# A change to a kernel

A Trainium2 kernel in raw Bass for eight cores. Each change is traced through the code before it is run; then its result is given, and at the end why.

## The inputs

The reference program's inputs, by name, type and shape, before any split over the cores:

~~~text
x: float32 [32, 512, 512]
cond_1024: float32 [32, 512]
mask_BxS_bk0: bool [32, 512]
L0_cond_ada_w: float32 [512, 1536]
L0_cond_ada_b: float32 [1536]
L0_cond_ssm_w1: float32 [512, 512]
L0_cond_ssm_b1: float32 [512]
L0_cond_ssm_w2: float32 [512, 512]
L0_cond_ssm_b2: float32 [512]
L0_cond_bwd_w1: float32 [512, 512]
L0_cond_bwd_b1: float32 [512]
L0_cond_bwd_w2: float32 [512, 512]
L0_cond_bwd_b2: float32 [512]
L0_cond_ffada_w: float32 [512, 1536]
L0_cond_ffada_b: float32 [1536]
L0_cond_ff_w1: float32 [512, 1024]
L0_cond_ff_b1: float32 [1024]
L0_cond_ff_w2: float32 [1024, 512]
L0_cond_ff_b2: float32 [512]
~~~

## The kernel

This version passes the check below. Parts that the changes do not touch are left out, as marked.

~~~python
from contextlib import ExitStack
import concourse.bass as bass
from concourse import mybir
F32 = mybir.dt.float32
BF16 = mybir.dt.bfloat16
F32R = mybir.dt.float32r
U32 = mybir.dt.uint32
I32 = mybir.dt.int32
ALU = mybir.AluOpType
ACT = mybir.ActivationFunctionType
AX = mybir.AxisListType
CORES = 8
P = 128
EPS = 1e-6
DMA = 16
CAP = 288
def build(nc, x, cond, mask, ada_w, ada_b, ssm_w1, ssm_b1, ssm_w2, ssm_b2, bwd_w1, bwd_b1, bwd_w2, bwd_b2,
          ffada_w, ffada_b, ff_w1, ff_b1, ff_w2, ff_b2, out):
    B, S, D = x.shape
    T = B * S
    C = T // P
    K = D // P
    J = 4
    W = J * P
    N = C // J
    LAST = N - 1
    PER = P // B
    HID = ff_w1.shape[1]
    M = HID // P
    HALF = M // 2
    G = 3
    SLOTS = G * P
    GROUP = [min(P, CAP - P * g) for g in range(G)]
    RING = 3
    NOT_MASKED = float(4 * T)
    TURN_AFTER = [2, 3, 4, 5]
    LATE_TURN_AFTER = [3, 4, 5, 6]
    GATE_AFTER, ADD_AFTER = [0, 2, 4, 5], [1, 3, 4, 6]
    assert HID == 2 * D and K == HALF == J and C == N * J and P % B == 0 and B * K == P and SLOTS - P < CAP <= SLOTS <= W
    ctx = ExitStack()
    with ctx:
        def sb(name, shape, dt=F32):
            return ctx.enter_context(nc.sbuf_tensor(name, shape, dt))
        def sem(name):
            return ctx.enter_context(nc.semaphore(name))
        w1_hi, w1_lo = sb("w1_hi", [P, K, HID], F32R), sb("w1_lo", [P, K, HID], F32R)
        w2_hi, w2_lo = sb("w2_hi", [P, M, D], F32R), sb("w2_lo", [P, M, D], F32R)
        with nc.sbuf_tensor("early", [P, 2 * K * D + P], F32) as first:
# ... lines 49 to 58 left out
        scaleT, shiftT = sb("scaleT", [P, K, B]), sb("shiftT", [P, K, B])
        with nc.sbuf_tensor("finding", [P, 3 * W], F32) as finding, nc.sbuf_tensor("exact", [P, W], F32R) as exact:
# ... lines 61 to 71 left out
        upto, before, ones = halves[:, 0:P], halves[:, P:2 * P], halves[:, 2 * P:3 * P]
        cond_sb, silu_sb = whole[0:B, 0, :], whole[0:B, 1, :]
        siluT, spread, pick = sb("siluT", [P, K, B]), sb("spread", [P, P]), sb("pick", [P, B])
        ident = sb("ident", [P, P])[:, :]
        one = sb("one", [P, 1])
        columns = sb("columns", [P, 2 * M + 2 * K])
        b1_b, b1_a = columns[:, 0:M], columns[:, M:2 * M]
        scale_col, shift_col = columns[:, 2 * M:2 * M + K], columns[:, 2 * M + K:2 * M + 2 * K]
# ... lines 80 to 93 left out
        ps_o = [ctx.enter_context(nc.psum_tensor(f"ps_o{j}", [P, 512], F32)) for j in range(J)]
        ps_h = [ctx.enter_context(nc.psum_tensor(f"ps_h{i}", [P, 512], F32)) for i in range(2)]
        ps_x = [ctx.enter_context(nc.psum_tensor(f"ps_x{i}", [P, 512], F32)) for i in range(2)]
        norm_d = nc.dram_tensor("norm_rows", [P * J, D], F32).ap()
        ssm_d = nc.dram_tensor("ssm_rows", [CAP, D], F32).ap()
        mid_d = nc.dram_tensor("mid_rows", [T, D], F32).ap()
# ... lines 100 to 114 left out
        consts_set, zeros_set, ident_ready, zeroed = (
            sem("consts_set"), sem("zeros_set"), sem("ident_ready"), sem("zeroed"))
        silu_done, cond_turned, siluT_ready, columns_turned, columns_ready = (
            sem("silu_done"), sem("cond_turned"), sem("siluT_ready"), sem("columns_turned"), sem("columns_ready"))
        first_done, kept, mods_done, tables_ready, gate_b2_ready, b2_summed = (
            sem("first_done"), sem("kept"), sem("mods_done"), sem("tables_ready"), sem("gate_b2_ready"),
            sem("b2_summed"))
# ... lines 122 to 134 left out
        pick_ready, spread_ready, parts_done, parts_ready = (
            sem("pick_ready"), sem("spread_ready"), sem("parts_done"), sem("parts_ready"))
# ... lines 137 to 158 left out
        def wait_alone(eng, semaphore, value):
            eng.wait_ge(semaphore, value)
            eng.sem_inc(waited, 1)
        def x_tile(t):
            return x_sb[:, J * (t % 2):J * (t % 2) + J, :]
        def outside(eng):
            eng.wait_ge(counts_ready, 1)
            return eng.value_load(counts[0:1, 0:1], min_val=0, max_val=T * T)
        def to_all(vec):
            return vec.rearrange("(o d) -> o d", o=1).to_broadcast([P, vec.shape[0]])
        def to_rows(vec):
            return vec.rearrange("(o d) -> o d", o=1).to_broadcast([B, vec.shape[0]])
        def third(w, c):
            return w.rearrange("(k p) (c n) -> c p k n", p=P, c=3)[c]
        def w1_cut(w, m):
            return w[:, :, P * m:P * m + P]
        def raw_w1(m):
            return raw[:, m // HALF, :, P * (m % HALF):P * (m % HALF) + P]
        def raw_w2(m):
            return raw[:, 2 + m // HALF, m % HALF, :]
        def ring_w1(ring, i):
            return ring[:, i % RING, :].rearrange("p (k n) -> p k n", k=K)
        def ring_raw(i):
            part = [3, 0, 1, 2][i // HALF]
            if i < M:
                return raw[:, part, :, P * (i % HALF):P * (i % HALF) + P]
            return raw[:, part, i % HALF, :]
# ... lines 186 to 190 left out
        def _(sp):
# ... lines 192 to 199 left out
            def w1_columns(w):
                return w.rearrange("(k p) n -> p k n", p=P)
            def w2_rows(w):
                return w.rearrange("(m p) n -> p m n", p=P)
# ... lines 204 to 209 left out
            def load_x(t):
                sp.dma_start(x_tile(t), x_cols[:, J * t:J * t + J, :]).then_inc(x_in[t - 1], DMA)
# ... lines 212 to 215 left out
            def load_third(i, w, c):
                sp.dma_start(thirds[i], third(w, c)).then_inc(third_in[i], DMA)
# ... lines 218 to 240 left out
            def store_out(t):
                sp.wait_ge(b.out_ready, J * t + J)
                sp.dma_start(out_cols[:, J * t:J * t + J, :], x_tile(t)).then_inc(out_stored[t], DMA)
# ... lines 244 to 262 left out
            def all_stored():
                sp.wait_ge(out_stored[2], DMA)
                sp.wait_ge(out_stored[LAST], DMA * (J - 1 + len(last_halves)))
            with sp.If(masked > CAP):
                all_stored()
                sp.sem_inc(again, 1)
                for r, (first, second) in enumerate((((ssm_w1, bwd_w1), (ssm_w2, bwd_w2)),
                                                     ((ff_w1[:, 0:D], ff_w1[:, D:HID]),
                                                      (ff_w2[0:D, :], ff_w2[D:HID, :])))):
                    if r:
                        sp.wait_ge(again_stored, DMA * N)
                    for i, w in enumerate((*first, *second)):
                        if r:
                            sp.wait_ge(again_lo, 2 * M)
                        sp.dma_start(raw[:, i, :, :], w1_columns(w) if i < 2 else w2_rows(w)).then_inc(again_raw, DMA)
                    for t in range(N):
                        s = N * r + t
                        if s:
                            sp.wait_ge(again_stored, DMA * s)
                        of = mid_cols if r else x_cols
                        sp.dma_start(x_tile(0), of[:, J * t:J * t + J, :]).then_inc(again_in, DMA)
                        sp.wait_ge(g_.out_ready, J * s + J)
                        to = out_cols if r else mid_cols
                        sp.dma_start(to[:, J * t:J * t + J, :], x_tile(0)).then_inc(again_stored, DMA)
                sp.wait_ge(again_stored, DMA * 2 * N)
            all_stored()
        @block.gpsimd
        def _(pool):
            def count_up(to, pattern, base, per_partition):
                nc.gpsimd.iota(to, pattern=pattern, base=base, channel_multiplier=per_partition,
                               allow_small_or_imprecise_dtypes=True).then_inc(consts_set, 1)
            nc.gpsimd.memset(ident, 0.0).then_inc(zeros_set, 1)
            nc.gpsimd.memset(minus_half[:, :], -0.5).then_inc(consts_set, 1)
            pool.wait_ge(zeros_set, 1)
            nc.gpsimd.affine_select(out=ident, in_=ident, compare_op=ALU.not_equal, fill=1.0, base=0,
                                    pattern=[[-1, P]], channel_multiplier=1).then_inc(ident_ready, 1)
            count_up(diff, [[1, P]], 0, -1)
            count_up(slot_no, [[1, SLOTS]], 0, 0)
            count_up(col_no[:, :], [[0, 1]], 0, 1)
            count_up(slot_of[:, :], [[P, G]], 0, 1)
            nc.gpsimd.memset(table_a[:, 0:3, :], 0.0).then_inc(zeroed, 1)
            nc.gpsimd.memset(gate_b, 0.0).then_inc(zeroed, 1)
            def power(pipe, t):
                for i, (first, end) in enumerate(((0, J - 1), (J - 1, J))):
                    pool.wait_ge(pipe.var_ready, 2 * t + i + 1)
                    nc.gpsimd.tensor_tensor(out=rstd[:, first:end], in0=var_eps[:, first:end],
                                            in1=minus_half[:, first:end], op=ALU.pow).then_inc(pipe.rstd_ready, 1)
            power(b, 0)
            for m in range(M):
                pool.wait_ge(w1_hi_ready, m + 1)
                nc.gpsimd.tensor_tensor(w1_cut(w1_lo, m), raw_w1(m), w1_cut(w1_hi, m).bitcast(F32), ALU.subtract
                                        ).then_inc(w1_lo_ready, 1)
            for m in range(M):
                pool.wait_ge(w2_hi_ready, m + 1)
                nc.gpsimd.tensor_tensor(w2_lo[:, m, :], raw_w2(m), w2_hi[:, m, :].bitcast(F32), ALU.subtract
                                        ).then_inc(w2_lo_ready, 1)
            pool.wait_ge(b2_in, 2 * DMA)
            pool.wait_ge(mods_done, 1)
            nc.gpsimd.tensor_tensor(b2_a, b2_a, gate_b2, ALU.add).then_inc(b2_summed, 1)
            power(b, 1)
            power(a, 0)
            wait_alone(pool, tok_ready, 1)
            wait_alone(pool, norm_stored, DMA)
            for g in range(G):
                nc.gpsimd.indirect_dma_start(
                    out=xc[0:GROUP[g], g, :], out_offset=None, in_=norm_d,
                    in_offset=bass.IndirectOffsetOnAxis(ap=tok_no[0:GROUP[g], g:g + 1], axis=0)
                ).then_inc(xc_in[g], DMA)
            power(b, 2)
            for i in range(2 * M):
                pool.wait_ge(ring_hi_ready, i + 1)
                if i < M:
                    to, cut = ring_w1(ring_lo, i), ring_w1(ring_hi, i)
                else:
                    to, cut = ring_lo[:, i % RING, :], ring_hi[:, i % RING, :]
                nc.gpsimd.tensor_tensor(to, ring_raw(i), cut.bitcast(F32), ALU.subtract).then_inc(ring_lo_ready, 1)
            nc.gpsimd.memset(over, 0.0).then_inc(over_zeroed, 1)
            wait_alone(pool, over_zeroed, 1)
            wait_alone(pool, over_ready, 1)
            wait_alone(pool, rows_stored, G * DMA)
            for j in range(J):
                nc.gpsimd.indirect_dma_start(
                    out=over[:, j, :], out_offset=None, in_=ssm_d[0:CAP, :],
                    in_offset=bass.IndirectOffsetOnAxis(ap=over_no[:, j:j + 1], axis=0),
                    bounds_check=CAP - 1, oob_is_err=False).then_inc(over_in[j], DMA)
            power(b, 3)
            masked = outside(pool)
            with pool.If(masked > CAP):
                for s in range(2 * N):
                    power(g_, s)
        @block.scalar
        def _(act):
            act.dma_start(cond_sb, cond).then_inc(cond_in, DMA)
            act.wait_ge(cond_in, DMA)
            nc.scalar.activation(silu_sb, cond_sb, ACT.Silu).then_inc(silu_done, 1)
            row = 0
            with nc.allow_non_contiguous_dma(reason="rows of 512 bytes"):
                for vec in (ff_b1, ssm_b1, bwd_b1, ffada_b[D:2 * D], ffada_b[0:D]):
                    n = vec.shape[0] // P
                    act.dma_start(biases[row:row + n, :], vec.rearrange("(m p) -> m p", p=P)).then_inc(columns_in, DMA)
                    row += n
            def load_table(func):
                act.wait_ge(consts_set, 1)
                nc.scalar.activation(spare[:, :], minus_half[:, 0:1], func)
            def cut(to, of):
                return nc.scalar.activation(to, of, ACT.Copy)
            def cut_w1(m):
                cut(w1_cut(w1_hi, m), raw_w1(m)).then_inc(w1_hi_ready, 1)
            def cut_w2(m):
                act.wait_ge(w2_in[m // HALF], DMA)
                cut(w2_hi[:, m, :], raw_w2(m)).then_inc(w2_hi_ready, 1)
            def cut_input(pipe, ready, t, banks=(0, 1, 0, 1), of=ps_x, width=W, chunks=range(K)):
                for k in chunks:
                    act.wait_ge(ready, K * t + k + 1)
                    cut(y_hi[:, k, 0:width], of[banks[k]][:, 0:width]).then_inc(pipe.y_hi_ready, 1)
            def cut_hidden(pipe, s, b1, func, width=W, between=lambda m: None):
                for m in range(M):
                    act.wait_ge(pipe.h_summed, M * s + m + 1)
                    if m >= 2:
                        act.wait_ge(pipe.h_lo_ready, M * s + m - 1)
                    summed = ps_h[m % 2][:, 0:width]
                    nc.scalar.activation(whole[:, m % 2, 0:width], summed, func, bias=b1[:, m:m + 1])
                    nc.scalar.activation(h_hi[:, m, 0:width], summed, func, bias=b1[:, m:m + 1]
                                         ).then_inc(pipe.h_hi_ready, 1)
                    between(m)
            load_table(ACT.Gelu_apprx_tanh)
            for i in range(2):
                act.wait_ge(parts_done, i + 1)
                for part in (slice(0, D // 2), slice(D // 2, D)):
                    cut(whole[:, i, part], ps_x[i][:, part]).then_inc(parts_ready, 1)
            act.wait_ge(w1_in[0], DMA)
            cut_w1(0)
            cut_input(b, b.shifted, 0, range(K), ps_o, W, (0,))
            cut_w1(1)
            cut_input(b, b.shifted, 0, range(K), ps_o, W, range(1, K))
            act.wait_ge(w1_in[1], DMA)
            cut_w1(2)
            cut_w1(3)
            act.wait_ge(columns_ready, 2)
            def cut_weights(m):
                for i in (2 * m, 2 * m + 1):
                    if i < HALF:
                        act.wait_ge(w1_in[2], DMA)
                        cut_w1(HALF + i)
                    elif i < HALF + M:
                        cut_w2(i - HALF)
            cut_hidden(b, 0, b1_b, ACT.Gelu_apprx_tanh, W, cut_weights)
            for i in range(4):
                act.wait_ge(mods_done, i + 1)
                if tables[i] is scale_a:
                    last = nc.scalar.activation(tables[i], third_banks[i][:, :], ACT.Identity, bias=one[:, 0:1])
                else:
                    last = cut(tables[i], third_banks[i][:, :])
                last.then_inc(tables_ready, 1)
            cut_input(b, b.shifted, 1)
            cut_hidden(b, 1, b1_b, ACT.Gelu_apprx_tanh)
            load_table(ACT.Gelu)
            def cut_ring(i):
                act.wait_ge(ssm_in[i // HALF], DMA)
                if i < RING:
                    act.wait_ge(tok_ready, 1)
                elif i - RING < M:
                    act.wait_ge(a.h_summed, i - RING + 1)
                else:
                    act.wait_ge(ring_used, i - RING - M + 1)
                to = ring_w1(ring_hi, i) if i < M else ring_hi[:, i % RING, :]
                cut(to, ring_raw(i)).then_inc(ring_hi_ready, 1)
            for i in range(RING):
                cut_ring(i)
            cut_input(a, a.x_turned, 0, (0, 1, 0, 1), ps_x, CAP)
            cut_hidden(a, 0, b1_a, ACT.Gelu, CAP, lambda m: cut_ring(m + RING))
            load_table(ACT.Gelu_apprx_tanh)
# ... lines 435 to 437 left out
            for k in range(K):
                act.wait_ge(b.shifted, K * 2 + k + 1)
                cut(y_hi[:, k, :], ps_x[k % 2][:, :]).then_inc(b.y_hi_ready, 1)
                if k < M - RING - 3:
                    cut_ring(M + RING + 3 + k)
            act.wait_ge(a.o_summed, 1)
            for f in range(K // 2):
                cut(xhat[:, f, 0:CAP], ps_o[f][:, 0:CAP]).then_inc(so_copied, 1)
            for t in (2, 3):
                cut_hidden(b, t, b1_b, ACT.Gelu_apprx_tanh)
                if t < LAST:
                    cut_input(b, b.shifted, t + 1)
            masked = outside(act)
            with act.If(masked > CAP):
                act.wait_ge(again, 1)
                for r in range(2):
                    act.wait_ge(again_raw, DMA * 4 * (r + 1))
                    if r:
                        act.wait_ge(again_stored, DMA * N)
                    for m in range(M):
                        cut(w1_cut(w1_hi, m), raw_w1(m)).then_inc(again_hi, 1)
                    for m in range(M):
                        cut(w2_hi[:, m, :], raw_w2(m)).then_inc(again_hi, 1)
                    for t in range(N):
# ... lines 462 to 465 left out
                        cut_hidden(g_, N * r + t, (b1_a, b1_b)[r], (ACT.Gelu, ACT.Gelu_apprx_tanh)[r])
                act.wait_ge(again_stored, DMA)
        @block.vector
        def _(dve):
            steps = [0]
            def link(ins):
                steps[0] += 1
                ins.then_inc(dve_step, 1)
                dve.wait_ge(dve_step, steps[0])
            nc.vector.memset(one[:, :], 1.0)
            nc.vector.memset(ones, 1.0)
            def measure(pipe, t, tokens, arrived=None):
                def variance(first, end):
                    dve.wait_ge(pipe.mean_done, J * t + end)
                    nc.vector.tensor_scalar(var_eps[:, first:end], mean_var[:, first:end, 1], EPS, None, ALU.add
                                            ).then_inc(pipe.var_ready, 1)
                for j in range(J + 1):
                    if j < J:
                        if arrived:
                            dve.wait_ge(arrived[j], DMA)
                        nc.vector.bn_stats(stats[:, j, :], tokens[:, j, :]).then_inc(pipe.stats_done, 1)
                    if j:
                        dve.wait_ge(pipe.stats_done, J * t + j)
                        nc.vector.bn_aggr(mean_var[:, j - 1, :], stats[:, j - 1, :]).then_inc(pipe.mean_done, 1)
                    if j == J - 1:
                        variance(0, j)
                    if j == J:
                        variance(j - 1, j)
            def scale(pipe, t, tokens, to, by, columns=range(J)):
                dve.wait_ge(pipe.mean_done, J * t + J)
                for j in columns:
                    nc.vector.scalar_tensor_tensor(out=to[:, j, :], in0=tokens[:, j, :], scalar=mean_var[:, j, 0:1],
                                                   in1=by, op0=ALU.subtract, op1=ALU.mult).then_inc(pipe.scaled, 1)
            def normal(pipe, t, to, plus):
                for j in range(J):
                    dve.wait_ge(pipe.rstd_ready, 2 * t + 1 + (j == J - 1))
                    dve.wait_ge(pipe.scaled, J * t + j + 1)
                    nc.vector.scalar_tensor_tensor(out=to[:, j, :], in0=to[:, j, :], scalar=rstd[:, j:j + 1],
                                                   in1=plus, op0=ALU.mult, op1=ALU.add).then_inc(pipe.xhat_ready, 1)
            def centre(pipe, t, tokens):
                dve.wait_ge(pipe.mean_done, J * t + J)
                for j in range(J):
                    dve.wait_ge(pipe.rstd_ready, 2 * t + 1 + (j == J - 1))
                    nc.vector.tensor_scalar(xhat[:, j, :], tokens[:, j, :], mean_var[:, j, 0:1], rstd[:, j:j + 1],
                                            ALU.subtract, ALU.mult).then_inc(pipe.xhat_ready, 1)
            def by_token(bank):
                return bank[:, :].rearrange("p (j b q) -> p j b q", j=J, b=B)
            def to_tokens(table):
                return table.rearrange("p (o b u) -> p o b u", o=1, u=1).to_broadcast([P, J, B, PER])
            def modulate(pipe, t, k, bank, by):
                dve.wait_ge(pipe.x_turned, K * t + k + 1)
                nc.vector.tensor_tensor(by_token(bank), by_token(bank), to_tokens(by), ALU.mult).then_inc(pipe.scaled, 1)
            def add_shift(pipe, t, k, bank, plus):
                dve.wait_ge(pipe.scaled, K * t + k + 1)
                nc.vector.tensor_tensor(by_token(bank), by_token(bank), to_tokens(plus), ALU.add).then_inc(pipe.shifted, 1)
            def chunk_input(pipe, t, k, between=lambda: None):
                modulate(pipe, t, k, ps_x[k % 2], scaleT[:, k, :])
                between()
                add_shift(pipe, t, k, ps_x[k % 2], shiftT[:, k, :])
            def low_input(pipe, t, banks=(0, 1, 0, 1), of=ps_x, width=W, chunks=range(K)):
                for k in chunks:
                    dve.wait_ge(pipe.y_hi_ready, K * t + k + 1)
                    nc.vector.tensor_tensor(y_lo[:, k, 0:width], of[banks[k]][:, 0:width],
                                            y_hi[:, k, 0:width].bitcast(F32), ALU.subtract
                                            ).then_inc(pipe.y_lo_ready, 1)
            def low_hidden(pipe, s, between=lambda m: None, width=W):
                for m in range(M):
                    dve.wait_ge(pipe.h_hi_ready, M * s + m + 1)
                    nc.vector.tensor_tensor(h_lo[:, m, 0:width], whole[:, m % 2, 0:width],
                                            h_hi[:, m, 0:width].bitcast(F32), ALU.subtract
                                            ).then_inc(pipe.h_lo_ready, 1)
                    between(m)
            def find_1():
                dve.wait_ge(mask_in, DMA)
                dve.wait_ge(consts_set, 5)
                nc.vector.tensor_copy(mask_bf[:, :], mask_u8[:, :]).then_inc(mask_ready, 1)
                link(nc.vector.tensor_copy(mask_f[:, :], mask_u8[:, :]))
                nc.vector.tensor_scalar(unmasked[:, :], mask_f[:, C - J:C], -NOT_MASKED, NOT_MASKED, ALU.mult, ALU.add)
                nc.vector.tensor_scalar(upto, diff, 0.0, None, ALU.is_ge).then_inc(mask_ready, 1)
                nc.vector.tensor_scalar(before, diff, 0.0, None, ALU.is_gt).then_inc(mask_ready, 1)
                with nc.allow_low_precision("counts up to 16 are exact"):
                    nc.vector.tensor_reduce(tallies[:, 0:1], mask_f[:, 0:C - J], AX.X, ALU.add)
                    nc.vector.tensor_reduce(tallies[:, 1:2], mask_f[:, C - J:C], AX.X, ALU.add).then_inc(mask_ready, 1)
            def find_2():
                dve.wait_ge(totals_ps, 1)
                nc.vector.tensor_copy(totals[:, :], ps_h[1][0:J, 0:P]).then_inc(totals_ready, 1)
                link(nc.vector.tensor_copy(col_total[:, :], ps_h[1][0:J, 0:1]))
                nc.vector.tensor_copy(last_count[:, :], ps_h[1][0:1, P + 1:P + 2])
                link(nc.vector.tensor_copy(other_count[:, :], ps_h[1][0:1, P:P + 1]))
                nc.vector.scalar_tensor_tensor(out=counts[0:1, 0:1], in0=other_count[:, :], scalar=float(T),
                                               in1=last_count[:, :], op0=ALU.mult, op1=ALU.add
                                               ).then_inc(counts_ready, 1)
            def find_3():
                dve.wait_ge(ranks_ps, 1)
                nc.vector.tensor_copy(finder[:, 0:P - 1], ps_h[1][0:J, 2 * P:3 * P - 1])
                link(nc.vector.tensor_copy(edges[:, 1:2], ps_h[1][0:J, 3 * P - 1:3 * P]))
                nc.vector.tensor_copy(finder[:, P - 1:P], col_no[:, :])
                nc.vector.tensor_tensor(edges[:, 0:1], edges[:, 1:2], col_total[:, :], ALU.subtract)
                link(nc.vector.tensor_scalar(in_col, slot_no, edges[:, 1:2], None, ALU.is_lt))
                nc.vector.scalar_tensor_tensor(out=col_hot, in0=slot_no, scalar=edges[:, 0:1], in1=in_col,
                                               op0=ALU.is_ge, op1=ALU.mult).then_inc(col_hot_ready, 1)
                nc.vector.tensor_tensor(over_no[:, :], ps_h[1][:, 3 * P:3 * P + J], unmasked[:, :], ALU.add
                                        ).then_inc(over_ready, 1)
            def find_4():
                dve.wait_ge(found_ps, 1)
                found = ps_x[0][:, 0:SLOTS].rearrange("p (g i) -> p g i", g=G)
                slots = slot_of[:, :].rearrange("p (g o) -> p g o", o=1)
                link(nc.vector.tensor_tensor(upto_slot, found[:, :, 0:P - 1], slots.to_broadcast([P, G, P - 1]),
                                             ALU.is_le))
                link(nc.vector.tensor_reduce(place[:, :], upto_slot, AX.X, ALU.add))
                nc.vector.scalar_tensor_tensor(out=tok_no[:, :], in0=place[:, :], scalar=float(J),
                                               in1=found[:, :, P - 1], op0=ALU.mult, op1=ALU.add
                                               ).then_inc(tok_ready, 1)
            find_1()
            dve.wait_ge(cond_turned, 1)
            nc.vector.tensor_copy(siluT[:, :, :], ps_h[0][:, 0:K * B].rearrange("p (k b) -> p k b", k=K)
                                  ).then_inc(siluT_ready, 1)
            find_2()
            dve.wait_ge(ident_ready, 1)
            for k in range(K):
                rows = slice(B * k, B * k + B)
                nc.vector.tensor_copy(pick[rows, :], ident[rows, rows]).then_inc(pick_ready, 1)
            measure(b, 0, x_tile(0), [x0_in[j // 2] for j in range(J)])
            centre(b, 0, x_tile(0))
            dve.wait_ge(columns_turned, 1)
            nc.vector.tensor_copy(columns[:, :], ps_h[0][:, 0:2 * M + 2 * K]).then_inc(columns_ready, 1)
            dve.wait_ge(columns_ready, 1)
            nc.vector.tensor_scalar(scale_col, scale_col, 1.0, None, ALU.add).then_inc(columns_ready, 1)
            find_3()
            def add_parts(i, bank, rows):
                nc.vector.tensor_tensor(whole[:, i % 2, :], bank[:, :], rows, ALU.add).then_inc(parts_ready, 1)
            def keep(i, table, bank, bias, first, end):
                dve.wait_ge(first_done, i + 1)
                bias = bias[:, first:end].rearrange("p (k o) -> p k o", o=1).to_broadcast([P, end - first, B])
                nc.vector.tensor_tensor(table[:, first:end, :], bias,
                                        bank[:, B * first:B * end].rearrange("p (k b) -> p k b", b=B), ALU.add
                                        ).then_inc(kept, 1)
                dve.wait_ge(kept, i + 1)
            dve.wait_ge(columns_ready, 2)
            keep(0, scaleT, ps_o[K - 1], scale_col, 0, K)
            for k in range(K - 1):
                modulate(b, 0, k, ps_o[k], scaleT[:, k, :])
            keep(1, shiftT, ps_h[1], shift_col, 0, 1)
            add_shift(b, 0, 0, ps_o[0], shiftT[:, 0, :])
            keep(2, shiftT, ps_x[1], shift_col, 1, K)
            add_shift(b, 0, 1, ps_o[1], shiftT[:, 1, :])
            modulate(b, 0, K - 1, ps_o[K - 1], scaleT[:, K - 1, :])
            for k in range(2, K):
                add_shift(b, 0, k, ps_o[k], shiftT[:, k, :])
            low_input(b, 0, range(K), ps_o)
            def between_0(m):
                if m == 1:
                    find_4()
                if m == 2:
                    for k in range(K):
                        rows = slice(B * k, B * k + B)
                        nc.vector.tensor_copy(
                            spread[rows, :].rearrange("p (b q) -> p b q", q=PER),
                            ident[rows, rows].rearrange("p (b o) -> p b o", o=1).to_broadcast([B, B, PER])
                        ).then_inc(spread_ready, 1)
            def based(t):
                nc.vector.tensor_tensor(x_tile(t), x_tile(t), table_b[:, 1:2, :].to_broadcast([P, J, D]), ALU.add
                                        ).then_inc(b.biased, 1)
            def gate_sub(t, j, summed, part=slice(0, D)):
                nc.vector.tensor_tensor(summed, summed, gate_b[:, part], ALU.mult).then_inc(b.gated, 1)
            def add_sub(t, j, summed, part=slice(0, D), more=0):
                dve.wait_ge(b.gated, J * t + j + 1 + more)
                to = x_tile(t)[:, j, part]
                nc.vector.tensor_tensor(to, summed, to, ALU.add).then_inc(b.out_ready, 1)
            def gate_tile(t):
                dve.wait_ge(b.biased, t + 1)
                dve.wait_ge(b.o_summed, t + 1)
                for j in range(J):
                    gate_sub(t, j, ps_o[j][:, :])
                for j in range(J):
                    add_sub(t, j, ps_o[j][:, :])
            low_hidden(b, 0, between_0)
            dve.wait_ge(rows_in, 4 * DMA)
            dve.wait_ge(b.h_lo_ready, M)
            for i in range(4):
                dve.wait_ge(parts_done, 3 + i)
                if i >= 2:
                    dve.wait_ge(mods_done, i - 1)
                add_parts(i, third_banks[i], tables[i])
            dve.wait_ge(x_in[0], DMA)
            measure(b, 1, x_tile(1))
            centre(b, 1, x_tile(1))
# ... lines 653 to 672 left out
            def between_1(m):
                if m == 0:
                    gate_sub(0, 0, ps_o[0][:, :])
                    gate_sub(0, 1, ps_o[1][:, :])
                    add_sub(0, 0, ps_o[0][:, :])
                if m == 1:
                    add_sub(0, 1, ps_o[1][:, :])
                    gate_sub(0, 2, ps_o[2][:, :])
                    gate_sub(0, 3, ps_o[3][:, :])
                if m == 2:
                    add_sub(0, 2, ps_o[2][:, :])
                    add_sub(0, 3, ps_o[3][:, :])
# ... lines 685 to 688 left out
            centre(b, 2, x_tile(2))
            low_input(a, 0, (0, 1, 0, 1), ps_x, CAP)
            dve.wait_ge(b.biased, 2)
            dve.wait_ge(b.o_summed, 2)
            def between_a(m):
                if m in GATE_AFTER:
                    gate_sub(1, GATE_AFTER.index(m), ps_o[GATE_AFTER.index(m)][:, :])
                if m in ADD_AFTER:
                    add_sub(1, ADD_AFTER.index(m), ps_o[ADD_AFTER.index(m)][:, :])
# ... lines 698 to 704 left out
            def ssm_row(g):
                n = GROUP[g]
                dve.wait_ge(so_turned, g + 1)
                nc.vector.tensor_tensor(ssm_rows[0:n, g, :], ps_o[g][0:n, :], b2_a[0:n, :], ALU.add
                                        ).then_inc(a.out_ready, 1)
            def gate_over(j):
                dve.wait_ge(over_in[j], DMA)
                nc.vector.tensor_tensor(over[:, j, :], over[:, j, :], gate_a, ALU.mult).then_inc(over_gated, 1)
            def add_over(j):
                dve.wait_ge(over_gated, j + 1)
                to = x_tile(3)[:, j, :]
                nc.vector.tensor_tensor(to, to, over[:, j, :], ALU.add).then_inc(x3_fixed, 1)
            def between_2(m):
                if m == 0:
# ... lines 719 to 755 left out
            with dve.If(masked > CAP):
                dve.wait_ge(again, 1)
                for r in range(2):
# ... lines 759 to 766 left out
                    for t in range(N):
# ... lines 768 to 781 left out
                        if r:
                            nc.vector.tensor_tensor(tokens, tokens, table_b[:, 1:2, :].to_broadcast([P, J, D]), ALU.add
                                                    ).then_inc(g_.biased, 1)
                            dve.wait_ge(g_.biased, J * N + t + 1)
                        dve.wait_ge(g_.o_summed, s + 1)
                        for j in range(J):
                            if r:
                                nc.vector.tensor_tensor(ps_o[j][:, :], ps_o[j][:, :], gate_b, ALU.mult
                                                        ).then_inc(g_.gated, 1)
                                dve.wait_ge(g_.gated, J * s + j + 1)
                                nc.vector.tensor_tensor(tokens[:, j, :], ps_o[j][:, :], tokens[:, j, :], ALU.add
                                                        ).then_inc(g_.out_ready, 1)
                            else:
                                nc.vector.tensor_tensor(ps_o[j][:, :], ps_o[j][:, :], b2_a, ALU.add
                                                        ).then_inc(g_.biased, 1)
                                dve.wait_ge(g_.biased, J * s + j + 1)
# ... lines 798 to 800 left out
                                nc.vector.scalar_tensor_tensor(
                                    out=tokens[:, j, :], in0=ps_o[j][:, :], scalar=mask_f[:, J * t + j:J * t + j + 1],
                                    in1=tokens[:, j, :], op0=ALU.mult, op1=ALU.add).then_inc(g_.out_ready, 1)
                dve.wait_ge(again_in, DMA)
        @block.tensor
        def _(pe):
            def idle_matmuls(n):
                for _ in range(n):
                    nc.tensor.matmul(ps_h[0][:, 0:P], ident, ident, start=True, stop=True)
            pe.wait_ge(ident_ready, 1)
            idle_matmuls(4)
            pe.wait_ge(silu_done, 1)
            for k in range(K):
                last = nc.tensor.transpose(ps_h[0][:, B * k:B * k + B], silu_sb[:, P * k:P * k + P], ident[0:B, 0:B])
            last.then_inc(cond_turned, 1)
            column = mask_bf[:, C - J:C]
            pe.wait_ge(mask_ready, 4)
            nc.tensor.matmul(ps_h[1][:, P:P + 2], ones, tallies[:, :], start=True, stop=True)
            nc.tensor.matmul(ps_h[1][0:J, 0:P], column, ones, start=True, stop=True).then_inc(totals_ps, 1)
            pe.wait_ge(siluT_ready, 1)
            pe.wait_ge(counts_ready, 1)
            nc.tensor.matmul(ps_h[1][0:J, 2 * P:3 * P], column, upto, start=True, stop=False)
            nc.tensor.matmul(ps_h[1][0:J, 2 * P:3 * P], before[0:J, 0:J], totals[:, :], start=False, stop=True)
            nc.tensor.matmul(ps_h[1][:, 3 * P:3 * P + J], before, column, start=True, stop=False)
            nc.tensor.matmul(ps_h[1][:, 3 * P:3 * P + J], totals[:, :], before[0:J, 0:J], start=False, stop=True
                             ).then_inc(ranks_ps, 1)
            idle_matmuls(10)
            def strips(to, of, arrived, meanwhile=0):
                for k in range(K):
                    if k == K // 2:
                        idle_matmuls(meanwhile)
                    if k % 2 == 0:
                        pe.wait_ge(arrived[k // 2], DMA)
                    last = nc.tensor.matmul(to[B * k:B * k + B, :], siluT[:, k, :], of[:, k, :], start=True, stop=True,
                                            tile_position=(0, B * k))
                last.then_inc(parts_done, 1)
            def spread_parts(i, to, part=slice(0, D)):
                return nc.tensor.matmul(to, spread[:, :], whole[:, i % 2, part], start=True, stop=True)
            def pick_parts(i, to, k):
                return nc.tensor.matmul(to[:, B * k:B * k + B], whole[:, i, P * k:P * k + P], pick[:, :],
                                        start=True, stop=True)
            def turn_first(k):
                for j in range(J):
                    last = nc.tensor.transpose(ps_o[k][:, P * j:P * j + P], xhat[:, j, P * k:P * k + P], ident)
                last.then_inc(b.x_turned, 1)
            strips(ps_x[0], early[:, 0, :, :], early_in[0:2], 3)
            pe.wait_ge(b.xhat_ready, J)
            turn_first(0)
            pe.wait_ge(columns_in, 5 * DMA)
            nc.tensor.transpose(ps_h[0][:, 0:2 * M + 2 * K], biases, ident[0:2 * M + 2 * K, 0:2 * M + 2 * K]
                                ).then_inc(columns_turned, 1)
            pe.wait_ge(pick_ready, K)
            for k in range(K):
                pe.wait_ge(parts_ready, 1 + k // 2)
                last = pick_parts(0, ps_o[K - 1], k)
            last.then_inc(first_done, 1)
            turn_first(1)
            strips(ps_x[1], early[:, 1, :, :], early_in[2:4])
            turn_first(2)
            pe.wait_ge(over_ready, 1)
            pe.wait_ge(parts_ready, 3)
            pick_parts(1, ps_h[1], 0).then_inc(first_done, 1)
            pe.wait_ge(parts_ready, 4)
            for k in range(1, K):
                last = pick_parts(1, ps_x[1], k)
            last.then_inc(first_done, 1)
            pe.wait_ge(kept, 1)
            turn_first(3)
            pe.wait_ge(columns_ready, 1)
            idle_matmuls(1)
            def turn_chunk(pipe, t, k):
                if k == 0:
                    pe.wait_ge(pipe.xhat_ready, J * t + J)
                if k >= 2:
                    pe.wait_ge(pipe.y_lo_ready, K * t + k - 1)
                for j in range(J):
                    last = nc.tensor.transpose(ps_x[k % 2][:, P * j:P * j + P], xhat[:, j, P * k:P * k + P], ident)
                last.then_inc(pipe.x_turned, 1)
            def turn_slots(k):
                if k >= 2:
                    pe.wait_ge(a.y_lo_ready, k - 1)
                for g in range(G):
                    n = GROUP[g]
                    if k == 0:
                        pe.wait_ge(xc_in[g], DMA)
                    last = nc.tensor.transpose(ps_x[k % 2][:, P * g:P * g + n], xc[0:n, g, P * k:P * k + P],
                                               ident[0:n, 0:n])
                last.then_inc(a.x_turned, 1)
            def first_steps():
                def product(m, k, w, y, **ends):
                    return nc.tensor.matmul(ps_h[m][:, :], w[:, k, P * m:P * m + P], y[:, k, :], **ends)
                for k in range(K):
                    pe.wait_ge(b.y_hi_ready, k + 1)
# ... lines 894 to 899 left out
                    if k == 0:
                        pe.wait_ge(kept, 3)
                        pe.wait_ge(w1_hi_ready, 2)
                    product(1, k, w1_hi, y_hi, start=(k == 0), stop=False)
# ... lines 904 to 906 left out
                for m in range(2):
# ... lines 908 to 911 left out
                    find_slots(m)
            def layer1(pipe, s, between=lambda m: None, steps=range(M)):
                for m in steps:
                    if m >= 2:
                        pe.wait_ge(pipe.h_hi_ready, M * s + m - 1)
                    if pipe is b and s == 0:
                        pe.wait_ge(w1_lo_ready, m + 1)
                    to, part = ps_h[m % 2][:, :], slice(P * m, P * m + P)
                    for k in range(K):
                        if m == 0:
# ... lines 922 to 929 left out
                    between(m)
            def add_products(j, m, to, part=slice(0, D)):
                hi, lo = h_hi[:, m, P * j:P * j + P], h_lo[:, m, P * j:P * j + P]
                nc.tensor.matmul(to, hi, w2_hi[:, m, part], start=(m == 0), stop=False)
                nc.tensor.matmul(to, hi, w2_lo[:, m, part], start=False, stop=False)
                return nc.tensor.matmul(to, lo, w2_hi[:, m, part], start=False, stop=(m == M - 1))
            def layer2(pipe, s, turn, turn_after=TURN_AFTER):
                for m in range(M):
                    if pipe is b and s == 0:
                        pe.wait_ge(w2_lo_ready, m + 1)
                    pe.wait_ge(pipe.h_lo_ready, M * s + m + 1)
                    for j in range(J):
                        last = add_products(j, m, ps_o[j][:, :])
                    if m == M - 1:
                        last.then_inc(pipe.o_summed, 1)
                    if m in turn_after:
                        turn(turn_after.index(m))
            def find_slots(m):
                if m == 1:
                    pe.wait_ge(col_hot_ready, 1)
                    for g in range(G):
                        last = nc.tensor.matmul(ps_x[0][:, P * g:P * g + P], col_hot[:, P * g:P * g + P], finder,
                                                start=True, stop=True)
                    last.then_inc(found_ps, 1)
            first_steps()
            layer1(b, 0, find_slots, range(2, M))
            def later_strips(i):
                strips(third_banks[i], thirds[i], (third_in[i], third_in[i]))
            def later_table(i):
                if i == 0:
                    pe.wait_ge(spread_ready, K)
                pe.wait_ge(parts_ready, 5 + i)
                spread_parts(i, third_banks[i][:, :]).then_inc(mods_done, 1)
            later_strips(0)
            later_strips(1)
            pe.wait_ge(tok_ready, 1)
            later_strips(2)
            later_table(0)
            later_strips(3)
            later_table(1)
            later_table(2)
            later_table(3)
            pe.wait_ge(tables_ready, 2)
            def turn_after_tables(k):
                if k == 0:
                    pe.wait_ge(tables_ready, 4)
                turn_chunk(b, 1, k)
            layer2(b, 0, turn_after_tables, LATE_TURN_AFTER)
            layer1(b, 1)
            pe.wait_ge(b.out_ready, J)
            layer2(b, 1, turn_slots)
            for m in range(M):
                if m >= 2:
                    pe.wait_ge(a.h_hi_ready, m - 1)
                pe.wait_ge(ring_lo_ready, m + 1)
                cut_hi, cut_lo = ring_w1(ring_hi, m), ring_w1(ring_lo, m)
                for k in range(K):
                    if m == 0:
                        pe.wait_ge(a.y_lo_ready, k + 1)
                    to, hi, lo = ps_h[m % 2][:, 0:CAP], y_hi[:, k, 0:CAP], y_lo[:, k, 0:CAP]
                    nc.tensor.matmul(to, cut_hi[:, k, :], hi, start=(k == 0), stop=False)
                    nc.tensor.matmul(to, cut_hi[:, k, :], lo, start=False, stop=False)
# ... lines 992 to 994 left out
            for m in range(M):
# ... lines 996 to 998 left out
                for f in range(K):
                    if m == 0 and f == K - 1:
                        pe.wait_ge(b.out_ready, 2 * J)
                    part = slice(P * f, P * f + P)
                    hi, lo, to = h_hi[:, m, 0:CAP], h_lo[:, m, 0:CAP], ps_o[f][:, 0:CAP]
                    nc.tensor.matmul(to, cut_hi[:, part], hi, start=(m == 0), stop=False)
# ... lines 1005 to 1009 left out
            def turn_ssm(m):
                if m == 0:
                    pe.wait_ge(so_copied, K)
                    for g in range(G):
                        n = GROUP[g]
                        for f in range(K):
                            last = nc.tensor.transpose(ps_o[g][0:n, P * f:P * f + P], xhat[:, f, P * g:P * g + n],
                                                       ident)
                        last.then_inc(so_turned, 1)
            layer1(b, 2, turn_ssm)
# ... lines 1020 to 1023 left out
            for j in range(J - 1):
# ... lines 1025 to 1028 left out
                last.then_inc(b.o_summed, 1)
            for bank, part in last_halves:
                for m in range(M):
                    last = add_products(J - 1, m, bank, part)
                last.then_inc(b.o_summed, 1)
            masked = outside(pe)
# ... lines 1035 to 1045 left out
WEIGHTS = ['L0_cond_ada_w', 'L0_cond_ada_b', 'L0_cond_ssm_w1', 'L0_cond_ssm_b1', 'L0_cond_ssm_w2', 'L0_cond_ssm_b2',
           'L0_cond_bwd_w1', 'L0_cond_bwd_b1', 'L0_cond_bwd_w2', 'L0_cond_bwd_b2', 'L0_cond_ffada_w',
           'L0_cond_ffada_b', 'L0_cond_ff_w1', 'L0_cond_ff_b1', 'L0_cond_ff_w2', 'L0_cond_ff_b2']
def kernel(**inputs):
# ... lines 1050 to 1053 left out
    rows, length, features = x.shape
# ... lines 1055 to 1057 left out
    def share(array, core):
        return np.ascontiguousarray(np.stack([array[b, (core + b) % CORES::CORES][order] for b in range(rows)]))
    same = {name: np.ascontiguousarray(np.asarray(inputs[name])) for name in ['cond_1024'] + WEIGHTS}
    maps = [dict(same, x=share(x, core), mask=share(mask, core)) for core in range(CORES)]
    nc = bacc.Bacc("TRN2", target_bir_lowering=False, num_devices=CORES)
    args = [nc.dram_tensor(f"in_{name}", maps[0][name].shape, mybir.dt.from_np(maps[0][name].dtype),
                           kind="ExternalInput").ap() for name in ['x', 'cond_1024', 'mask'] + WEIGHTS]
    args.append(nc.dram_tensor("out_0", (rows, length // CORES, features), F32, kind="ExternalOutput").ap())
# ... lines 1066 to 1069 left out
    for core in range(CORES):
# ... lines 1071 to 1074 left out
~~~

## The check

Each version is built for the chip and then run in the instruction-level simulator with its race detector on. The run must end, and the outputs must be finite and agree with the reference within bounds. A version can fail by a data race, a semaphore race, a deadlock, NaN or inf, wrong values, a read of memory that it has not written, or a refusal by the build. The simulator fills memory that was never written with NaN and refuses most reads of bytes that still belong to an earlier tile.

## Change 1, to the kernel above

~~~diff
--- before.py
+++ after.py
@@ -398,7 +398,7 @@
             act.wait_ge(w1_in[1], DMA)
             cut_w1(2)
             cut_w1(3)
-            act.wait_ge(columns_ready, 2)
+            act.wait_ge(columns_ready, 1)
             def cut_weights(m):
                 for i in (2 * m, 2 * m + 1):
                     if i < HALF:
@@ -582,32 +582,29 @@
                                   ).then_inc(siluT_ready, 1)
             find_2()
             dve.wait_ge(ident_ready, 1)
-            for k in range(K):
-                rows = slice(B * k, B * k + B)
-                nc.vector.tensor_copy(pick[rows, :], ident[rows, rows]).then_inc(pick_ready, 1)
+            nc.vector.tensor_reduce(pick[:, :], ident.rearrange("p (k b) -> p b k", k=K), AX.X, ALU.add
+                                    ).then_inc(pick_ready, 1)
             measure(b, 0, x_tile(0), [x0_in[j // 2] for j in range(J)])
             centre(b, 0, x_tile(0))
             dve.wait_ge(columns_turned, 1)
             nc.vector.tensor_copy(columns[:, :], ps_h[0][:, 0:2 * M + 2 * K]).then_inc(columns_ready, 1)
-            dve.wait_ge(columns_ready, 1)
-            nc.vector.tensor_scalar(scale_col, scale_col, 1.0, None, ALU.add).then_inc(columns_ready, 1)
             find_3()
             def add_parts(i, bank, rows):
                 nc.vector.tensor_tensor(whole[:, i % 2, :], bank[:, :], rows, ALU.add).then_inc(parts_ready, 1)
-            def keep(i, table, bank, bias, first, end):
+            def keep(i, table, bank, bias, plus, first, end):
                 dve.wait_ge(first_done, i + 1)
                 bias = bias[:, first:end].rearrange("p (k o) -> p k o", o=1).to_broadcast([P, end - first, B])
-                nc.vector.tensor_tensor(table[:, first:end, :], bias,
-                                        bank[:, B * first:B * end].rearrange("p (k b) -> p k b", b=B), ALU.add
-                                        ).then_inc(kept, 1)
+                nc.vector.scalar_tensor_tensor(out=table[:, first:end, :], in0=bias, scalar=plus,
+                                               in1=bank[:, B * first:B * end].rearrange("p (k b) -> p k b", b=B),
+                                               op0=ALU.add, op1=ALU.add).then_inc(kept, 1)
                 dve.wait_ge(kept, i + 1)
-            dve.wait_ge(columns_ready, 2)
-            keep(0, scaleT, ps_o[K - 1], scale_col, 0, K)
+            dve.wait_ge(columns_ready, 1)
+            keep(0, scaleT, ps_o[K - 1], scale_col, 1.0, 0, K)
             for k in range(K - 1):
                 modulate(b, 0, k, ps_o[k], scaleT[:, k, :])
-            keep(1, shiftT, ps_h[1], shift_col, 0, 1)
+            keep(1, shiftT, ps_h[1], shift_col, 0.0, 0, 1)
             add_shift(b, 0, 0, ps_o[0], shiftT[:, 0, :])
-            keep(2, shiftT, ps_x[1], shift_col, 1, K)
+            keep(2, shiftT, ps_x[1], shift_col, 0.0, 1, K)
             add_shift(b, 0, 1, ps_o[1], shiftT[:, 1, :])
             modulate(b, 0, K - 1, ps_o[K - 1], scaleT[:, K - 1, :])
             for k in range(2, K):
@@ -617,12 +614,10 @@
                 if m == 1:
                     find_4()
                 if m == 2:
-                    for k in range(K):
-                        rows = slice(B * k, B * k + B)
-                        nc.vector.tensor_copy(
-                            spread[rows, :].rearrange("p (b q) -> p b q", q=PER),
-                            ident[rows, rows].rearrange("p (b o) -> p b o", o=1).to_broadcast([B, B, PER])
-                        ).then_inc(spread_ready, 1)
+                    dve.wait_ge(pick_ready, 1)
+                    nc.vector.tensor_copy(spread[:, :].rearrange("p (b q) -> p b q", q=PER),
+                                          pick[:, :].rearrange("p (b o) -> p b o", o=1).to_broadcast([P, B, PER])
+                                          ).then_inc(spread_ready, 1)
             def based(t):
                 nc.vector.tensor_tensor(x_tile(t), x_tile(t), table_b[:, 1:2, :].to_broadcast([P, J, D]), ALU.add
                                         ).then_inc(b.biased, 1)
@@ -849,7 +844,7 @@
             pe.wait_ge(columns_in, 5 * DMA)
             nc.tensor.transpose(ps_h[0][:, 0:2 * M + 2 * K], biases, ident[0:2 * M + 2 * K, 0:2 * M + 2 * K]
                                 ).then_inc(columns_turned, 1)
-            pe.wait_ge(pick_ready, K)
+            pe.wait_ge(pick_ready, 1)
             for k in range(K):
                 pe.wait_ge(parts_ready, 1 + k // 2)
                 last = pick_parts(0, ps_o[K - 1], k)
@@ -957,7 +952,7 @@
                 strips(third_banks[i], thirds[i], (third_in[i], third_in[i]))
             def later_table(i):
                 if i == 0:
-                    pe.wait_ge(spread_ready, K)
+                    pe.wait_ge(spread_ready, 1)
                 pe.wait_ge(parts_ready, 5 + i)
                 spread_parts(i, third_banks[i][:, :]).then_inc(mods_done, 1)
             later_strips(0)
~~~

### Trace

1. Hunks in the diff's order.
- ACT: the wait before the first `cut_hidden` goes from `columns_ready` 2 to 1. It guards `b1_b` in `columns`.
- DVE: K copies into `pick` become one `tensor_reduce` of `ident`, with one increment of `pick_ready`.
- DVE: the in-place `scale_col` + 1, its wait and its increment are removed.
- DVE: `keep` gains `plus` and becomes `scalar_tensor_tensor`. It touches `scaleT`, `shiftT`, `ps_o[3]`, `ps_h[1]`, `ps_x[1]`, `first_done` and `kept`. The wait before the first `keep` becomes `columns_ready` 1.
- DVE, `between_0(2)`: K copies into `spread` become one copy from `pick`, behind a new wait on `pick_ready`, with one increment of `spread_ready`.
- PE: the wait on `pick_ready` goes from K to 1.
- PE: the wait on `spread_ready` goes from K to 1.

2. Shapes. `P = 128`. The calls of `turn_first` cover K chunks of 128. The assertions give `K == HALF == J = 4`, so D = 512, HID = 1024, M = 8. `B * K == P` gives B = 32 and `PER = P // B` = 4. `columns` is `[128, 2*8 + 2*4]` = `[128, 24]`.

3. Does the reduce give the same `pick`? The old loop set `pick[32k+r, b]` to `ident[32k+r, 32k+b]`, which is 1 when r = b. The new source is `ident.rearrange("p (k b) -> p b k", k=K)`, shape [128, 32, 4], whose element (p, b, k) is `ident[p, 32k+b]`.
- p = 0: b = 0, k = 0 gives 1, all else 0, so row 0 has a 1 at b = 0.
- p = 37: the only one is at column 37 = 32·1 + 5, so the 1 is at b = 5. The old loop at k = 1, r = 5 gives the same.
- p = 127: column 127 = 32·3 + 31, so b = 31.
Each sum has at most one 1, the rest zeros, exact in fp32. `AX.X` reduces the innermost dim (k), as `find_4` does with `upto_slot` into `place`. The output is `[128, 32]`, all of `pick`. Dim 0 is still the plain partition step, and the permuted dims stay within a partition. Source and destination are fp32, so this is no low-precision accumulation.

4. Is `ident` complete at that read? Pool clears it, waits for `zeros_set`, and runs `affine_select` with `.then_inc(ident_ready, 1)`. DVE has `dve.wait_ge(ident_ready, 1)` just before the reduce. No printed line writes `ident` afterwards. Closed by that wait.

5. `pick_ready` counts. There is now one increment, on the reduce. PE waits for 1 before `pick_parts(0, ps_o[K - 1], k)`, and the second set of `pick_parts` follows on the same queue. Old value K with one increment would have hung, but the printed wait changed. DVE's new wait for 1 is met long before `between_0(2)`. The only increment comes from one instruction, so no wait can be met by a different one.

6. Does `spread` match? Old: `spread[32k+r, 4b+q]` = `ident[32k+r, 32k+b]`. New: `spread[p, 4b+q]` = `pick[p, b]`. For p = 37, columns 20 to 23 are 1 in both. For p = 127, columns 124 to 127. The view is [128, 32, 4] on both sides and covers every byte of `spread`. PE waits for `spread_ready` 1 in `later_table(0)`, against one increment. Values and counts agree.

7. `pick` is now read later than before, after `find_4`. Could its bytes have been overwritten? `pick` is entered on `ctx` through `sb`, so its own allocation lives to the end. The suspicion is an overlay: `finding` and `exact` are released at the end of their `with`, and handles into them are used by the `find_` steps. Lines 61 to 71, which place the overlay, are left out. Among printed lines, `siluT`, `spread`, `pick` and `ident` are allocated after that block. `ident` lives across `find_1` to `find_3`, `siluT` across `find_2` and `find_3`, and both are read by PE later, so these two small tensors cannot share the bytes that the steps they live across write. Whether `upto_slot`, written in `find_4` only, sits elsewhere cannot be settled from the print. No printed line writes `pick` under another name. The doubt stays small and open.

8. `keep` as an instruction. `in0` is an SBUF broadcast [128, n, 32], `in1` is one PSUM bank, and `plus` is an immediate. The Trainium skill (PSUM) allows a VectorE instruction at most one tensor input from PSUM, and here there is exactly one. There is only one SBUF tensor input, so the rule on two SBUF inputs in different quadrants does not arise, and all start at partition 0 anyway. The output is fp32 in SBUF. Fine for engine and memory.

9. `keep` values. The operation is (in0 + scalar) + in1. For `scaleT`: (bias + 1.0) + bank, the same rounding order as before, where `scale_col` already held bias + 1. For `shiftT`: (bias + 0.0) + bank. Call arguments run in the order i, table, bank, bias, plus, first, end: `keep(0, scaleT, ps_o[K - 1], scale_col, 1.0, 0, K)` has n = 4 and bank columns 0 to 127. `keep(1, ..., 0.0, 0, 1)` takes columns 0 to 31. `keep(2, ..., 0.0, 1, K)` takes 32 to 127, as `pick_parts(1, ps_x[1], k)` wrote for k = 1 to 3. All three calls carry the extra argument.

10. Does another reader need `scale_col` with the 1 inside? The printed uses are the removed add and `keep(0)`. ACT uses `b1_b` and `b1_a`, columns 0 to 15, which the removed add never touched. The later `scale_a` table adds its 1 through `bias=one[:, 0:1]`.

11. `columns_ready` now reaches 1. Printed waiters: ACT 1, DVE 1, PE 1 before `idle_matmuls(1)`. None asks for 2. The left-out parts of `first_steps` and `layer1` are not guessed at.

12. What did the removed DVE wait cover? It preceded the in-place add, a read after write on one engine. The Trainium skill (VectorE) says the drain does not make such a read safe, so the question is whether `keep(0)` reads `columns` unguarded. `dve.wait_ge(columns_ready, 1)` stands immediately before it, after `find_3`. `find_3` reads `ps_h[1]` behind `ranks_ps` and writes `finder`, `edges` and others, none of them a printed view of `columns`. The columns copy reads `ps_h[0]`, and PE's next write there, the idle matmul, still waits for 1.

13. The weaker ACT wait: value 1 is raised by the copy of all 24 columns, so `bias=b1[:, m:m + 1]` is written. The writes to `whole` in `cut_hidden` stand behind `h_summed`, raised by PE after its `pick_parts` in queue order, and matmuls complete in order.

14. Banks around `keep`: `turn_first(3)` writes `ps_o[3]` after `pe.wait_ge(kept, 1)`, and `ps_h[1]` is written after `pe.wait_ge(kept, 3)`. DVE still waits for `kept` i + 1 before `modulate` or `add_shift` reads the table. Unchanged and sufficient.

15. Weighing. No fault follows from the printed lines: counts match, values are identical, and operands are legal. The riskiest new access is the late read of `pick` for `spread`. `dve.wait_ge(pick_ready, 1)` orders it after its writer, and only the unseen overlay keeps some doubt. The forecast is that the version passes.

Verdict before the run: it passes the check (chance of passing: 91 in 100).

### Result

The version passed the check. It also gave the right result on a Trainium2 chip.

## Why change 1 passed

A near version failed with a data race:

~~~text
RaceCondition: Serialization hazard (Pool instruction with Q7 core 2 writing SBUF partitions 32-47 then Pool instruction with Q7 core 0 writing SBUF partitions 32-47): the earlier instruction is Pool instruction #12 and engine Pool is only synchronized with Pool instructions through #8 when the current instruction issues; two Q7 cores both reading, or both writing, the same 16 SBUF partitions at the same time can corrupt data and hang the Pool engine (seen on trn2 hardware). Make the Pool engine wait for the earlier instruction's completion before it issues the current one.
Earlier instruction:
[cut]
~~~

From that version to this one (the hunks that bear on the fault; one other is left out):

~~~diff
--- before.py
+++ after.py
@@ -301,16 +301,6 @@
             count_up(col_no[:, :], [[0, 1]], 0, 1)
             count_up(slot_of[:, :], [[P, G]], 0, 1)
-            pool.wait_ge(ident_ready, 1)
-            for k in range(K):
-                rows = slice(B * k, B * k + B)
-                nc.gpsimd.tensor_copy(pick[rows, :], ident[rows, rows]).then_inc(pick_ready, 1)
             nc.gpsimd.memset(table_a[:, 0:3, :], 0.0).then_inc(zeroed, 1)
             nc.gpsimd.memset(gate_b, 0.0).then_inc(zeroed, 1)
-            for k in range(K):
-                rows = slice(B * k, B * k + B)
-                nc.gpsimd.tensor_copy(
-                    spread[rows, :].rearrange("p (b q) -> p b q", q=PER),
-                    ident[rows, rows].rearrange("p (b o) -> p b o", o=1).to_broadcast([B, B, PER])
-                ).then_inc(spread_ready, 1)
             def power(pipe, t):
                 for i, (first, end) in enumerate(((0, J - 1), (J - 1, J))):
@@ -592,27 +582,28 @@
                                   ).then_inc(siluT_ready, 1)
             find_2()
+            dve.wait_ge(ident_ready, 1)
+            nc.vector.tensor_reduce(pick[:, :], ident.rearrange("p (k b) -> p b k", k=K), AX.X, ALU.add
+                                    ).then_inc(pick_ready, 1)
             measure(b, 0, x_tile(0), [x0_in[j // 2] for j in range(J)])
             centre(b, 0, x_tile(0))
             dve.wait_ge(columns_turned, 1)
             nc.vector.tensor_copy(columns[:, :], ps_h[0][:, 0:2 * M + 2 * K]).then_inc(columns_ready, 1)
-            dve.wait_ge(columns_ready, 1)
-            nc.vector.tensor_scalar(scale_col, scale_col, 1.0, None, ALU.add).then_inc(columns_ready, 1)
             find_3()
             def add_parts(i, bank, rows):
                 nc.vector.tensor_tensor(whole[:, i % 2, :], bank[:, :], rows, ALU.add).then_inc(parts_ready, 1)
-            def keep(i, table, bank, bias, first, end):
+            def keep(i, table, bank, bias, plus, first, end):
                 dve.wait_ge(first_done, i + 1)
                 bias = bias[:, first:end].rearrange("p (k o) -> p k o", o=1).to_broadcast([P, end - first, B])
-                nc.vector.tensor_tensor(table[:, first:end, :], bias,
-                                        bank[:, B * first:B * end].rearrange("p (k b) -> p k b", b=B), ALU.add
-                                        ).then_inc(kept, 1)
+                nc.vector.scalar_tensor_tensor(out=table[:, first:end, :], in0=bias, scalar=plus,
+                                               in1=bank[:, B * first:B * end].rearrange("p (k b) -> p k b", b=B),
+                                               op0=ALU.add, op1=ALU.add).then_inc(kept, 1)
                 dve.wait_ge(kept, i + 1)
-            dve.wait_ge(columns_ready, 2)
-            keep(0, scaleT, ps_o[K - 1], scale_col, 0, K)
+            dve.wait_ge(columns_ready, 1)
+            keep(0, scaleT, ps_o[K - 1], scale_col, 1.0, 0, K)
             for k in range(K - 1):
                 modulate(b, 0, k, ps_o[k], scaleT[:, k, :])
-            keep(1, shiftT, ps_h[1], shift_col, 0, 1)
+            keep(1, shiftT, ps_h[1], shift_col, 0.0, 0, 1)
             add_shift(b, 0, 0, ps_o[0], shiftT[:, 0, :])
-            keep(2, shiftT, ps_x[1], shift_col, 1, K)
+            keep(2, shiftT, ps_x[1], shift_col, 0.0, 1, K)
             add_shift(b, 0, 1, ps_o[1], shiftT[:, 1, :])
             modulate(b, 0, K - 1, ps_o[K - 1], scaleT[:, K - 1, :])
@@ -623,4 +614,9 @@
                 if m == 1:
                     find_4()
+                if m == 2:
+                    dve.wait_ge(pick_ready, 1)
+                    nc.vector.tensor_copy(spread[:, :].rearrange("p (b q) -> p b q", q=PER),
+                                          pick[:, :].rearrange("p (b o) -> p b o", o=1).to_broadcast([P, B, PER])
+                                          ).then_inc(spread_ready, 1)
             def based(t):
                 nc.vector.tensor_tensor(x_tile(t), x_tile(t), table_b[:, 1:2, :].to_broadcast([P, J, D]), ALU.add
@@ -849,5 +845,5 @@
             nc.tensor.transpose(ps_h[0][:, 0:2 * M + 2 * K], biases, ident[0:2 * M + 2 * K, 0:2 * M + 2 * K]
                                 ).then_inc(columns_turned, 1)
-            pe.wait_ge(pick_ready, K)
+            pe.wait_ge(pick_ready, 1)
             for k in range(K):
                 pe.wait_ge(parts_ready, 1 + k // 2)
@@ -957,5 +953,5 @@
             def later_table(i):
                 if i == 0:
-                    pe.wait_ge(spread_ready, K)
+                    pe.wait_ge(spread_ready, 1)
                 pe.wait_ge(parts_ready, 5 + i)
                 spread_parts(i, third_banks[i][:, :]).then_inc(mods_done, 1)
~~~

The delicate point is who builds `pick` and `spread`. In the near version Pool did it with `tensor_copy` at start partitions 0, 32, 64 and 96, after `pool.wait_ge(ident_ready, 1)`. The rule comes from the message: two Q7 cores must not both write the same 16 partitions unless Pool waits for the earlier instruction. Cores are counted from the operand's start, so a full-height operand has partitions 32-47 on core 2, and `pick[rows, :]` at k = 1 has them on core 0.

The `ident_ready` wait covers work through `affine_select`, likely #8. The four `count_up` calls follow unwaited, which makes #12 likely `count_up(slot_of[:, :], ...)`, racing with the k = 1 copy. The text naming the pair is cut.

Here `nc.vector.tensor_reduce(pick[:, :], ...)` and the copy into `spread` run on VectorE, so Pool has no copy at a shifted start. The values hold: row p gets its single 1 at column p mod 32. `dve.wait_ge(ident_ready, 1)` orders the reduce after Pool's write of `ident`, and `dve.wait_ge(pick_ready, 1)` orders the later read. One increment each meets the PE waits of 1. The starting kernel was also protected by copying on VectorE.

The trace in hindsight. The forecast was right. Steps 3 to 6 decided it: same values in `pick` and `spread`, the `ident_ready` wait, and one increment per semaphore against waits of 1. Steps 8, 9 and 12 close `keep`: one PSUM tensor input, the 1.0 added in the same order, `columns_ready` waited just before.

Step 7 guessed at the overlay in left-out lines; the simulator pass and the right result on the chip make a shared-bytes fault unlikely. Step 11 left `first_steps` and `layer1` open; a further wait for `columns_ready` 2 would have hung, so the pass settles that. Step 13 rests on `h_summed` increments that are not printed.

To carry over. When small start-partition-shifted copies are moved between Pool and VectorE, check whether a Pool operand starting at 32, 64 or 96 follows an unwaited full-height Pool instruction on the same partitions; when K copies merge into one, recount each wait on their semaphore.
